# Attention block: three-slot query staging ring, reordered layer-norm and query-weight splits in the prologue, and one merged causal-mask matmul per score bank

A Trainium2 kernel in raw Bass, reviewed for correctness before it was run.

## The reference

~~~python
import numpy as np
import jax
import jax.numpy as jnp
def _softmax(x, axis=-1):
    return jax.nn.softmax(x, axis=axis)
def _gelu(x):
    return jax.nn.gelu(x, approximate=True)
def _silu(x):
    return jax.nn.silu(x)
def _sigmoid(x):
    return jax.nn.sigmoid(x)
def _layernorm(x, axis=-1, eps=1e-05):
    m = jnp.mean(x, axis=axis, keepdims=True)
    v = jnp.var(x, axis=axis, keepdims=True)
    return (x - m) / jnp.sqrt(v + eps)
def _scatter_add(tgt, idx, src, axis=0):
    return tgt.at[idx].add(src)
def _segment_sum(src, seg, n):
    return jax.ops.segment_sum(src, seg, n)
kernel_name = 'mk_macaron_d1_jaxref_r8_e11100'
def setup_inputs(seed: int=0):
    np.random.seed(seed)
    _w = jnp.asarray
    def _L0_attn_setup():
        import jax, jax.numpy as jnp
        import numpy as np
        N_HEADS = 16
        D_HEAD = 128
        D_MODEL = 256
        MAXLEN = 256
        key = jax.random.key(seed)
        ks = jax.random.split(key, 9)
        b, t = (2, 256)
        hd = N_HEADS * D_HEAD
        init = 0.02
        return {'x': jax.random.normal(ks[0], (b, t, D_MODEL), dtype=jnp.float32), 'Wq': jax.random.normal(ks[1], (D_MODEL, hd), dtype=jnp.float32) * init, 'bq': jnp.zeros((hd,), dtype=jnp.float32), 'Wk': jax.random.normal(ks[2], (D_MODEL, hd), dtype=jnp.float32) * init, 'bk': jnp.zeros((hd,), dtype=jnp.float32), 'Wv': jax.random.normal(ks[3], (D_MODEL, hd), dtype=jnp.float32) * init, 'bv': jnp.zeros((hd,), dtype=jnp.float32), 'Wo': jax.random.normal(ks[4], (hd, D_MODEL), dtype=jnp.float32) * init, 'bo': jnp.zeros((D_MODEL,), dtype=jnp.float32)}
    _L0_attn_in = _L0_attn_setup()
    def _L0_ffn_setup():
        import jax, jax.numpy as jnp
        import numpy as np
        B, S, D = (4, 512, 256)
        E, K, I, J = (8, 2, 176, 704)
        CAP_FACTOR = 1.25
        STD = 0.02
        def _moe_routed(x_flat, router, w_up_gate, w_down):
            T, d = x_flat.shape
            logits = jnp.einsum('td,de->te', x_flat, router)
            topk_logits, sel = jax.lax.top_k(logits, K)
            cw = jax.nn.softmax(topk_logits, axis=-1).astype(x_flat.dtype)
            C = int(np.ceil(T * K / E * CAP_FACTOR))
            e_flat = sel.reshape(-1)
            oh = jax.nn.one_hot(e_flat, E, dtype=jnp.int32)
            pos_all = jnp.cumsum(oh, axis=0) - oh
            pos = jnp.take_along_axis(pos_all, e_flat[:, None], axis=1)[:, 0]
            valid = pos < C
            safe_pos = jnp.where(valid, pos, C)
            tok = jnp.repeat(jnp.arange(T), K)
            buf = jnp.zeros((E, C, d), x_flat.dtype).at[e_flat, safe_pos].set(x_flat[tok], mode='drop')
            gate_up = jnp.einsum('ecd,edm->ecm', buf, w_up_gate)
            gate, up = jnp.split(gate_up, [I], axis=-1)
            h = jax.nn.silu(gate) * up
            out_buf = jnp.einsum('eci,eid->ecd', h, w_down)
            gathered = out_buf[e_flat, jnp.minimum(safe_pos, C - 1)]
            gathered = gathered * valid[:, None].astype(x_flat.dtype)
            w = cw.reshape(-1)
            y = jnp.zeros((T, d), x_flat.dtype).at[tok].add(w[:, None] * gathered)
            return y
        def _shared_mlp(x_flat, shared_w_up_gate, shared_w_down):
            gu = jnp.einsum('td,dm->tm', x_flat, shared_w_up_gate)
            gate, up = jnp.split(gu, [J], axis=-1)
            return jnp.einsum('tm,md->td', jax.nn.silu(gate) * up, shared_w_down)
        key = jax.random.key(seed)
        kx, kr, ku, kd, ksu, ksd = jax.random.split(key, 6)
        x = jax.random.normal(kx, (B, S, D), dtype=jnp.float32)
        router = STD * jax.random.truncated_normal(kr, -3, 3, (D, E), dtype=jnp.float32)
        w_up_gate = STD * jax.random.truncated_normal(ku, -3, 3, (E, D, 2 * I), dtype=jnp.float32)
        w_down = STD * jax.random.truncated_normal(kd, -3, 3, (E, I, D), dtype=jnp.float32)
        shared_w_up_gate = STD * jax.random.truncated_normal(ksu, -3, 3, (D, 2 * J), dtype=jnp.float32)
        shared_w_down = STD * jax.random.truncated_normal(ksd, -3, 3, (J, D), dtype=jnp.float32)
        return {'x': x, 'router': router, 'w_up_gate': w_up_gate, 'w_down': w_down, 'shared_w_up_gate': shared_w_up_gate, 'shared_w_down': shared_w_down}
    _L0_ffn_in = _L0_ffn_setup()
    _d = {'L0_attn_x': _L0_attn_in['x'], 'L0_attn_Wq': _L0_attn_in['Wq'], 'L0_attn_bq': _L0_attn_in['bq'], 'L0_attn_Wk': _L0_attn_in['Wk'], 'L0_attn_bk': _L0_attn_in['bk'], 'L0_attn_Wv': _L0_attn_in['Wv'], 'L0_attn_bv': _L0_attn_in['bv'], 'L0_attn_Wo': _L0_attn_in['Wo'], 'L0_attn_bo': _L0_attn_in['bo'], 'L0_ffn_router': _L0_ffn_in['router'], 'L0_ffn_w_up_gate': _L0_ffn_in['w_up_gate'], 'L0_ffn_w_down': _L0_ffn_in['w_down'], 'L0_ffn_shared_w_up_gate': _L0_ffn_in['shared_w_up_gate'], 'L0_ffn_shared_w_down': _L0_ffn_in['shared_w_down']}
    _x0 = _d['L0_attn_x']
    _d['L0_attn_x'] = jax.random.normal(jax.random.fold_in(jax.random.key(seed), 1), (8, 256, 256), dtype=_x0.dtype)
    del _x0
    return _d
def reference(L0_attn_x, L0_attn_Wq, L0_attn_bq, L0_attn_Wk, L0_attn_bk, L0_attn_Wv, L0_attn_bv, L0_attn_Wo, L0_attn_bo, L0_ffn_router, L0_ffn_w_up_gate, L0_ffn_w_down, L0_ffn_shared_w_up_gate, L0_ffn_shared_w_down):
    def _L0_attn_ref(x, Wq, bq, Wk, bk, Wv, bv, Wo, bo):
        import jax, jax.numpy as jnp
        import numpy as np
        N_HEADS = 16
        D_HEAD = 128
        D_MODEL = 256
        MAXLEN = 256
        b, t, _ = x.shape
        h, dh = (N_HEADS, D_HEAD)
        scale = 1.0 / np.sqrt(dh).astype(np.float32)
        q = (x @ Wq + bq).reshape(b, h, t, dh)
        k = (x @ Wk + bk).reshape(b, t, h, dh).transpose(0, 2, 3, 1)
        v = (x @ Wv + bv).reshape(b, t, h, dh).transpose(0, 2, 1, 3)
        logits = jnp.einsum('bhtd,bhds->bhts', q, k) * scale
        mask = jnp.triu(jnp.full((t, t), -jnp.inf, dtype=x.dtype), k=1)
        weights = jax.nn.softmax(logits + mask, axis=-1)
        out = jnp.einsum('bhts,bhsd->bhtd', weights, v)
        out = out.transpose(0, 2, 1, 3).reshape(b, t, h * dh)
        return out @ Wo + bo
    def _L0_ffn_ref(x, router, w_up_gate, w_down, shared_w_up_gate, shared_w_down):
        import jax, jax.numpy as jnp
        import numpy as np
        B, S, D = (4, 512, 256)
        E, K, I, J = (8, 2, 176, 704)
        CAP_FACTOR = 1.25
        STD = 0.02
        def _moe_routed(x_flat, router, w_up_gate, w_down):
            T, d = x_flat.shape
            logits = jnp.einsum('td,de->te', x_flat, router)
            topk_logits, sel = jax.lax.top_k(logits, K)
            cw = jax.nn.softmax(topk_logits, axis=-1).astype(x_flat.dtype)
            C = int(np.ceil(T * K / E * CAP_FACTOR))
            e_flat = sel.reshape(-1)
            oh = jax.nn.one_hot(e_flat, E, dtype=jnp.int32)
            pos_all = jnp.cumsum(oh, axis=0) - oh
            pos = jnp.take_along_axis(pos_all, e_flat[:, None], axis=1)[:, 0]
            valid = pos < C
            safe_pos = jnp.where(valid, pos, C)
            tok = jnp.repeat(jnp.arange(T), K)
            buf = jnp.zeros((E, C, d), x_flat.dtype).at[e_flat, safe_pos].set(x_flat[tok], mode='drop')
            gate_up = jnp.einsum('ecd,edm->ecm', buf, w_up_gate)
            gate, up = jnp.split(gate_up, [I], axis=-1)
            h = jax.nn.silu(gate) * up
            out_buf = jnp.einsum('eci,eid->ecd', h, w_down)
            gathered = out_buf[e_flat, jnp.minimum(safe_pos, C - 1)]
            gathered = gathered * valid[:, None].astype(x_flat.dtype)
            w = cw.reshape(-1)
            y = jnp.zeros((T, d), x_flat.dtype).at[tok].add(w[:, None] * gathered)
            return y
        def _shared_mlp(x_flat, shared_w_up_gate, shared_w_down):
            gu = jnp.einsum('td,dm->tm', x_flat, shared_w_up_gate)
            gate, up = jnp.split(gu, [J], axis=-1)
            return jnp.einsum('tm,md->td', jax.nn.silu(gate) * up, shared_w_down)
        b, s, d = x.shape
        x_flat = x.reshape(b * s, d)
        routed = _moe_routed(x_flat, router, w_up_gate, w_down)
        shared = _shared_mlp(x_flat, shared_w_up_gate, shared_w_down)
        return (routed + shared).reshape(b, s, d)
    x = L0_attn_x
    x = x + 0.5 * _L0_ffn_ref(_layernorm(x, axis=-1), L0_ffn_router, L0_ffn_w_up_gate, L0_ffn_w_down, L0_ffn_shared_w_up_gate, L0_ffn_shared_w_down)
    x = x + _L0_attn_ref(_layernorm(x, axis=-1), L0_attn_Wq, L0_attn_bq, L0_attn_Wk, L0_attn_bk, L0_attn_Wv, L0_attn_bv, L0_attn_Wo, L0_attn_bo)
    x = x + 0.5 * _L0_ffn_ref(_layernorm(x, axis=-1), L0_ffn_router, L0_ffn_w_up_gate, L0_ffn_w_down, L0_ffn_shared_w_up_gate, L0_ffn_shared_w_down)
    return x
_drawn_inputs = setup_inputs
def setup_inputs(seed=0):
    import zlib
    import numpy as np
    out = dict(_drawn_inputs(seed))
    spreads = {'L0_attn_bq': (0.0, 0.8),
     'L0_attn_bk': (0.0, 0.8),
     'L0_attn_bv': (0.0, 0.1),
     'L0_attn_bo': (0.0, 0.1)}
    factors = {'L0_attn_Wq': 8.0,
     'L0_attn_Wk': 8.0,
     'L0_ffn_router': 7.106,
     'L0_ffn_w_up_gate': 6.032,
     'L0_ffn_w_down': 6.03}
    for name, (base, spread) in spreads.items():
        noise = np.random.default_rng([zlib.crc32(name.encode()), seed]).standard_normal(out[name].shape)
        drawn = base * np.exp(spread * noise) if base else spread * noise
        out[name] = jnp.asarray(drawn.astype(out[name].dtype))
    for name, factor in factors.items():
        out[name] = (out[name] * factor).astype(out[name].dtype)
    return out
~~~

## The kernel before

This version passed the check below.

Parts that the change does not touch are left out, as marked.

~~~python
from contextlib import ExitStack
import concourse.bass as bass
from concourse import mybir
P = 128
F32 = mybir.dt.float32
F32R = mybir.dt.float32r
BF16 = mybir.dt.bfloat16
U32 = mybir.dt.uint32
ALU = mybir.AluOpType
ACT = mybir.ActivationFunctionType
AX_X = mybir.AxisListType.X
LN_EPS = 1e-5
MASKED = -3.0e38
CHUNK = 512
CT = CHUNK // P
CAP_FACTOR = 1.25
TOP_K = 2
D_HEAD = 128
class Split:
    def __init__(self, ctx, nc, name, shape):
        self.hi = ctx.enter_context(nc.sbuf_tensor(name + "_hi", shape, F32R))
        self.lo = ctx.enter_context(nc.sbuf_tensor(name + "_lo", shape, F32R))
def matmul3(nc, out, stationary, moving, first, last, **kw):
# ... lines 24 to 26 left out
    return nc.tensor.matmul(out, s_lo, m_hi, start=False, stop=last, **kw)
def pair(split, *at):
    return split.hi[at], split.lo[at]
def sub_rounded(eng, out_lo, full, hi):
# ... lines 31 to 40 left out
class Consts:
    def __init__(self, ctx, nc, n_experts):
        sb = lambda name, shape, dt: ctx.enter_context(nc.sbuf_tensor(name, shape, dt))
# ... lines 44 to 52 left out
    def build(self, pool, sem):
        E = self.expert_id.shape[1]
# ... lines 55 to 77 left out
class Sems:
    def __init__(self, nc):
        self.nc, self.all = nc, []
    def new(self, name):
        self.all.append(self.nc.alloc_semaphore(name))
# ... lines 83 to 86 left out
class LayerNorm:
    def __init__(self, ctx, sems, nc, tag, D, n_xn, xn_ctx=None):
        sb = lambda name, shape: ctx.enter_context(nc.sbuf_tensor(tag + name, shape, F32))
# ... lines 90 to 93 left out
        self.xn = [(xn_ctx or ctx).enter_context(nc.sbuf_tensor(f"{tag}xn{u}", [P, CT, D], F32)) for u in range(n_xn)]
# ... lines 95 to 101 left out
        self.KD = D // P
    def moments(self, dve, X, c):
        u = c % 2
        for a in range(CT):
# ... lines 106 to 112 left out
        dve.tensor_scalar(self.var_eps[u][:], self.mean_var[u][:, :, 1], LN_EPS, None,
                          ALU.add).then_inc(self.s_step, 1)
    def normalise(self, dve, X, c):
        u = c % 2
        if c >= len(self.xn):
# ... lines 118 to 123 left out
        ins.then_inc(self.s_xn, 1)
    def inverse_root(self, pool, consts, c):
        pool.wait_ge(self.s_step, 3 * c + 3)
        pool.tensor_tensor(self.rstd[c % 2][:], self.var_eps[c % 2][:], consts.minus_half[:],
# ... lines 128 to 147 left out
def ffn_block(sems, nc, tag, ps, C, X, w, x_in, out, xbuf, ybuf, fill_xbuf):
    D, E = w["router"].shape
    I = w["w_down"].shape[1]
    J = w["shared_w_down"].shape[0]
    NT = X.shape[1]
    T = NT * P
    NCH = NT // CT
    KD = D // P
    CAP = -(-int(T * TOP_K * CAP_FACTOR) // E)
    ST = CAP // P
    assert CAP % P == 0 and KD == 2 and NCH % 2 == 0
    JF, JR = J // P, J % P
    NJ = JF + 1
    IR = I - P
    UPW = 2 * P + 64 + IR
    HALF = CAP // 2
    NOSLOT = 4 * E * CAP
    UPS = 2 * NJ - 1
    GB = 8
    HS = 3
    SUG = NJ // 2
    with ExitStack() as ctx:
        sb = lambda name, shape, dt=F32: ctx.enter_context(nc.sbuf_tensor(tag + name, shape, dt))
        sem = lambda name: sems.new(tag + name)
        ln = LayerNorm(ctx, sems, nc, tag, D, NCH)
        XT = Split(ctx, nc, tag + "xT", [P, KD, T])
        raw_up = sb("raw_up", [P, KD, 2 * J])
        raw_dn = sb("raw_down", [P, NJ, D])
        SU = Split(ctx, nc, tag + "sh_up", [P, KD, 2 * J])
        SD = Split(ctx, nc, tag + "sh_down", [P, NJ, D])
        raw_r = sb("raw_router", [P, KD, E])
        RT = sb("router", [P, KD, 64], F32R)
        H = Split(ctx, nc, tag + "hidden", [P, HS * CHUNK])
        SG = sb("silu", [P, 2, CHUNK])
        HF = sb("prod", [P, 2, CHUNK])
        SILU0 = sb("silu_of_0", [P, 1])
        LT = sb("logitsT", [64, 2, CHUNK])
        LG = sb("logits", [P, CT, E])
        TOP = sb("top8", [P, CT, 8])
        IX = sb("top8_ix", [P, CT, 8], U32)
        IXF = sb("expert_of", [P, TOP_K, CT])
        OH = [sb(f"onehot{u}", [P, TOP_K * CT, E]) for u in range(2)]
        BASE = [sb(f"slot_base{u}", [P, TOP_K * CT]) for u in range(2)]
        M = [sb(f"chosen{u}", [P, CT, E], BF16) for u in range(2)]
        CARRY = [sb(f"carry{c}", [P, E], BF16) for c in range(NCH)]
        MS = sb("chosen_sum", [P, E])
        PK = sb("pos", [P, TOP_K * CT])
        POS = sb("onehot_pos", [P, TOP_K * CT, E])
        OVER = sb("over", [P, TOP_K * CT])
        SLOT = sb("slot", [P, TOP_K * CT])
        SCI = [sb(f"scatter_ix{c}", [P, TOP_K * CT], U32) for c in range(NCH)]
        GIX = sb("gather_ix_all", [P, NCH, TOP_K * CT], U32)
        VALID = sb("valid", [P, NCH, TOP_K * CT])
        GAP = sb("gap", [P, NCH, CT])
        CW = sb("combine_w", [P, NCH, TOP_K * CT])
        G = sb("gathered", [P, GB, TOP_K, D])
        raw_wu = sb("raw_wu", [P, KD, UPW])
        raw_wd = sb("raw_wd", [P, 2, D])
        WU = Split(ctx, nc, tag + "ex_up", [P, KD, UPW])
        WD = Split(ctx, nc, tag + "ex_down", [P, 2, D])
        XE = sb("ex_rows", [P, ST, D])
        XET = Split(ctx, nc, tag + "ex_xT", [P, KD, CAP])
        OE = sb("ex_out", [P, ST, D])
# ... lines 211 to 241 left out
        EH = [[m[:, i * CAP:(i + 1) * CAP] for i in range(2)] for m in (H.hi, H.lo)]
# ... lines 243 to 245 left out
        TG = [(0, 2), (2, 2), (4, 1)]
        EOB = (7, 3, 0, 1, 2)
        assert ST == 5
        TPB, LTB, LGB, POB = (6, 4, 6, 6), (6, 4, 6, 6), (7, 5, 7, 7), (6, 7, 6, 6)
# ... lines 250 to 307 left out
        def _(sp):
# ... lines 309 to 327 left out
            if fill_xbuf:
# ... lines 329 to 331 left out
                for z in range(2):
                    sp.dma_start(xbuf[z * half * P:(z + 1) * half * P, :].rearrange("(p r) d -> p r d", p=P),
                                 C.zeros[:, None, :].broadcast_to([P, half, D])).then_inc(s_fill, 16)
            def load_up(e):
                src = w["w_up_gate"][bass.ds(e, 1), :, :].rearrange("a (k p) n -> p (a k) n", p=P)
                for dst, at, n in ((0, 0, P), (P, I, P), (2 * P, P, IR), (2 * P + 64, I + P, IR)):
                    sp.dma_start(raw_wu[:, :, dst:dst + n], src[:, :, at:at + n]).then_inc(s_ewu, 16)
            def load_down(e):
                src = w["w_down"][bass.ds(e, 1), :, :].rearrange("a i d -> (a i) d")
# ... lines 341 to 368 left out
        def _(pool):
            open_at_one(pool, s_oe_free)
            if fill_xbuf:
                C.build(pool, s_const)
                pool.wait_ge(s_const, 3)
            nc.gpsimd.memset(raw_wu[:, :, 2 * P:UPW], 0.0).then_inc(s_ex_pad, 1)
            nc.gpsimd.memset(raw_wd[:, 1, :], 0.0).then_inc(s_ex_pad, 1)
            ln.inverse_root(nc.gpsimd, C, 0)
            ln.inverse_root(nc.gpsimd, C, 1)
# ... lines 378 to 382 left out
            pool.wait_ge(s_sd_hi, 2)
            sub_rounded(nc.gpsimd, SD.lo[:, 0:JF, :], raw_dn[:, 0:JF, :], SD.hi[:, 0:JF, :]).then_inc(s_sd_lo, 1)
            sub_rounded(nc.gpsimd, SD.lo[0:JR, JF, :], raw_dn[0:JR, JF, :], SD.hi[0:JR, JF, :]).then_inc(s_sd_lo, 1)
            ln.inverse_root(nc.gpsimd, C, 2)
            up_lo(2)
            if fill_xbuf:
                pool.wait_ge(s_fill, 32)
            for c in range(NCH):
                pool.wait_ge(s_slot, 1 + 5 * c + 5)
                for k in range(TOP_K):
                    for a in range(CT):
                        z = k * CT + a
                        nc.gpsimd.indirect_dma_start(
                            out=xbuf, out_offset=bass.IndirectOffsetOnAxis(ap=SCI[c][:, z:z + 1], axis=0),
                            in_=ln.xn[c][:, a, :], in_offset=None,
                            bounds_check=E * CAP - 1, oob_is_err=False).then_inc(s_scat[c], 16)
                if c == 0:
                    ln.inverse_root(nc.gpsimd, C, 3)
            def weights_up(e):
                pool.wait_ge(s_ewu_hi, e + 1)
                sub_rounded(nc.gpsimd, WU.lo[:], raw_wu[:], WU.hi[:]).then_inc(s_ewu_lo, 1)
            def expert(e):
                pool.wait_ge(s_ewd_hi, e + 1)
                sub_rounded(nc.gpsimd, WD.lo[:], raw_wd[:], WD.hi[:]).then_inc(s_ewd_lo, 1)
                if not isinstance(e, int):
                    weights_up(e + 1)
# ... lines 409 to 414 left out
            for t in range(NT):
                wait_past(pool, s_comb, 2 * (t // 2 * 2 - GB + 2))
                for k in range(TOP_K):
                    nc.gpsimd.indirect_dma_start(
                        out=G[:, t % GB, k, :], out_offset=None, in_=ybuf,
                        in_offset=bass.IndirectOffsetOnAxis(ap=GIX[:, t // CT, k * CT + t % CT:k * CT + t % CT + 1], axis=0),
                        bounds_check=E * CAP - 1, oob_is_err=True).then_inc(s_gat[t % GB], 16)
        @block.scalar
        def _(act):
# ... lines 424 to 515 left out
        def _(dve):
            open_at_one(dve, s_eprod, s_ehlo, s_ext_lo, s_slot)
            def moments(c):
                if x_in is not None:
                    dve.wait_ge(s_x[c], 16)
                ln.moments(nc.vector, X, c)
            def rank(c, u):
# ... lines 523 to 539 left out
                nc.vector.tensor_tensor(OH[u][:], C.expert_id[:, None, :].broadcast_to([P, TOP_K * CT, E]),
                                        ixf[:, :, None].broadcast_to([P, TOP_K * CT, E]), ALU.is_equal).then_inc(s_rank, 1)
                dve.wait_ge(s_rank, 6 * c + 5)
                nc.vector.tensor_tensor(M[u][:], OH[u][:, 0:CT, :], OH[u][:, CT:2 * CT, :], ALU.add).then_inc(s_chosen, 1)
# ... lines 544 to 548 left out
            def slots(c, u):
                dve.wait_ge(s_pos, c + 1)
                pos = bank(POB[c], CT * E).rearrange("p (a e) -> p a e", e=E)
                nc.vector.tensor_tensor(POS[:].rearrange("p (k a) e -> p k a e", a=CT),
                                        OH[u][:].rearrange("p (k a) e -> p k a e", a=CT),
                                        pos[:, None, :, :].broadcast_to([P, TOP_K, CT, E]), ALU.mult).then_inc(s_slot, 1)
                dve.wait_ge(s_slot, 1 + 5 * c + 1)
                nc.vector.tensor_reduce(PK[:], POS[:], AX_X, ALU.add).then_inc(s_slot, 1)
# ... lines 557 to 815 left out
def attention_block(sems, nc, tag, ps, C, X, io):
    T, D = X.shape[1] * P, X.shape[2]
    HD = io["L0_attn_Wq"].shape[1]
    NB, S = io["L0_attn_x"].shape[0:2]
    NH = HD // D_HEAD
    KD = D // P
    HG = 4
    NG = NH // HG
    NPAIR = NB // 2
    NW = 2
    SL = HG * NW
    RG = NPAIR // NW
    NR = NG * RG
    GW = HG * D_HEAD
    NCH = T // CHUNK
    SCALE = 1.0 / float(D_HEAD) ** 0.5
    assert 2 * S == CHUNK == GW and S == 2 * P and KD == 2 and NCH == NPAIR and D == 2 * P
    with ExitStack() as ctx:
        sb = lambda name, shape, dt=F32: ctx.enter_context(nc.sbuf_tensor(tag + name, shape, dt))
        sem = lambda name: sems.new(tag + name)
        setup = ExitStack()
        ln = LayerNorm(ctx, sems, nc, tag, D, 2, setup)
        RQ = setup.enter_context(nc.sbuf_tensor(tag + "raw_q", [P, 2, KD, CHUNK], F32))
        setup.close()
        V = Split(ctx, nc, tag + "v", [P, CT, GW])
        XT = Split(ctx, nc, tag + "xT", [P, KD, T])
        XV = Split(ctx, nc, tag + "xT_pair", [P, KD, CHUNK])
        RK = sb("raw_k", [P, HG, KD, D_HEAD])
        RV = sb("raw_v", [P, KD, GW])
        RO = sb("raw_o", [P, HG, D])
        WQ = Split(ctx, nc, tag + "wq", [P, KD, HD])
        WK = Split(ctx, nc, tag + "wk", [P, HG, KD, D_HEAD])
        WV = Split(ctx, nc, tag + "wv", [P, KD, GW])
        WO = Split(ctx, nc, tag + "wo", [P, HG, D])
        BIAS = sb("bias", [P, 3, NH])
        BROW = sb("bias_rows", [3 * NH, P])
        BO = sb("bo", [P, D])
        Q = Split(ctx, nc, tag + "q", [P, NW, 2, HG * S])
        QF = sb("q_full", [P, 2, CHUNK])
        K = Split(ctx, nc, tag + "k", [P, CHUNK])
        PR = sb("weights", [P, 2, 2, 3 * P])
        PT = Split(ctx, nc, tag + "weightsT", [P, 2, 3 * P])
        O = Split(ctx, nc, tag + "headT", [P, CHUNK])
        MX = sb("max", [P, 2, 3])
        NM = sb("neg_max", [P, 2, 2])
        SUM = sb("sum", [P, 2, 2])
        RS = sb("rsum", [P, 2, 2, 2])
        s_bo_in = sem("bo_in")
        s_bias, s_bt, s_bcol = sem("bias_in"), sem("biasT_psum"), sem("bias_cols")
        s_rk = [sem(f"raw_k_in{j}") for j in range(HG)]
        s_wq_in = [sem(f"wq_in{u}") for u in range(2)]
# ... lines 867 to 877 left out
        s_pt_hi, s_pt_lo = sem("weightsT_hi"), sem("weightsT_lo")
        s_pr, s_pr_hi, s_pr_lo = sem("proj_psum"), sem("proj_hi"), sem("proj_lo")
        s_qf = sem("q_full")
        s_eh = sem("out_steps")
        s_ya = sem("y_added")
        bank = lambda b, n=CHUNK: ps[:, b * CHUNK:b * CHUNK + n]
        SB, TB, YB, PB = (0, 1), (2, 3), 4, 6
        LNB = (4, 0, 2, 4)
        QB = HD // D_HEAD
        QT = S // QB
        NQ = QB * 2 * NW * HG * QT // CHUNK
        QC = QB // NQ
        NPR = 2 * SL + NW * CT + NQ
        QR = HD // CHUNK
        assert NPR % 2 == 0 and NW == 2 and NQ == 2 * QR
        def key_tile(d, s, first=False):
            return NQ + NPR * d + 2 * s + CT * ((s > 0) + (s > HG)) + (first and s == 0)
        def query_tile(d):
            return 1 if isinstance(d, int) and d == 0 else key_tile(d - 1, SL - 1) + 1
        def head_tile(d, s, last=False):
            if s < SL - 1:
                return key_tile(d, s) + 1
            return key_tile(d, s) + (0 if last else 1 + NQ)
        def value_tile(d, w):
            return key_tile(d, w * HG) + 2
        bank_of = lambda m: PB + m % 2
        def head_of(d, s):
            if s < 0:
                return ((d - 1) // RG) * HG + HG - 1
            if s == SL:
                return ((d + 1) // RG) * HG
            return (d // RG) * HG + s % HG
        q_quarter = lambda r: slice(r * CHUNK, (r + 1) * CHUNK)
        q_full = lambda r: QF[:, r % 2, :].rearrange("p (c b i) -> p c b i", c=QC, b=2 * NW)
        q_cols = lambda q, r: q[:].rearrange("p w b (i c) -> p c (w b) i", c=QB)[:, r * QC:(r + 1) * QC]
        block = ctx.enter_context(nc.Block())
        @block.sync
        def _(sp):
            def load_k(g, j):
                sp.dma_start(RK[:, j, :, :], io["L0_attn_Wk"][:, bass.ds(g * GW + j * D_HEAD, D_HEAD)]
                             .rearrange("(k p) n -> p k n", p=P)).then_inc(s_rk[j], 16)
            def load_v(g):
                sp.dma_start(RV[:], io["L0_attn_Wv"][:, bass.ds(g * GW, GW)]
                             .rearrange("(k p) n -> p k n", p=P)).then_inc(s_rv, 16)
            def load_o(g):
                sp.dma_start(RO[:], io["L0_attn_Wo"][bass.ds(g * GW, GW), :]
                             .rearrange("(h p) n -> p h n", p=P)).then_inc(s_ro, 16)
            def load_pair(p):
                cols = bass.ds(p * CHUNK, CHUNK)
                for to, at in ((XV.hi, XT.hi), (XV.lo, XT.lo)):
                    sp.dma_start(to[:].bitcast(F32), at[:, :, cols].bitcast(F32)).then_inc(s_xv, 16)
            def load_q(r):
                sp.dma_start(RQ[:, r % 2, :, :], io["L0_attn_Wq"][:, q_quarter(r)]
# ... lines 931 to 938 left out
            load_v(0)
            sp.dma_start(BO[:], io["L0_attn_bo"][None, :].broadcast_to([P, D])).then_inc(s_bo_in, 16)
            load_o(0)
            for r in range(2, QR):
# ... lines 943 to 947 left out
            def next_pairs(g, n):
                for p in range(n):
                    sp.wait_ge(s_pr, value_tile(RG * g + p // NW, p % NW) + CT)
                    sp.wait_ge(ln.s_lo, 2 * NCH)
                    load_pair((p + 1) % NPAIR)
# ... lines 953 to 961 left out
            next_pairs(NG - 1, NPAIR - 1)
            sp.wait_ge(s_xv, 32 * NW * NR)
        @block.gpsimd
        def _(pool):
            def split(dst_hi, dst_lo, raw, sem, count):
                nc.gpsimd.tensor_copy(dst_hi, raw).then_inc(sem, 1)
                pool.wait_ge(sem, count + 1)
                sub_rounded(nc.gpsimd, dst_lo, raw, dst_hi).then_inc(sem, 1)
            def split_k(g, j):
                hold(pool, s_rk[j], 16 * (g + 1))
# ... lines 972 to 974 left out
                split(WV.hi[:], WV.lo[:], RV[:], s_wv, 2 * g)
            def split_o(g, j):
                hold(pool, s_ro, 16 * (g + 1))
                split(WO.hi[:, j], WO.lo[:, j], RO[:, j], s_wo, 2 * (HG * g + j))
            def norms(n, u):
                hold(pool, s_rs, 2 * n + 1)
                for t, cols in enumerate((slice(0, P), slice(P, 3 * P))):
                    nc.gpsimd.tensor_scalar(PR[:, u, 0, cols], PR[:, u, 0, cols], RS[:, u, 0, t:t + 1], None,
                                            ALU.mult).then_inc(s_norm[0], 1)
            ln.inverse_root(nc.gpsimd, C, 0)
            ln.inverse_root(nc.gpsimd, C, 1)
            split_k(0, 0)
            ln.inverse_root(nc.gpsimd, C, 2)
            ln.inverse_root(nc.gpsimd, C, 3)
            for r in range(QR // 2, QR):
                pool.wait_ge(s_wq_hi, r + 1)
                sub_rounded(nc.gpsimd, WQ.lo[:, :, q_quarter(r)], RQ[:, r % 2, :, :], WQ.hi[:, :, q_quarter(r)]
                            ).then_inc(s_wq_lo_late, 1)
            split_k(0, 1)
            split_v(0)
            split_k(0, 2)
            split_k(0, 3)
            def add_bo(c):
                pool.wait_ge(s_bo_in, 16)
                pool.wait_ge(ln.s_xn, c + 1)
                x = X[:, c * CT:(c + 1) * CT, :]
                nc.gpsimd.tensor_tensor(x, x, BO[:, None, :].broadcast_to([P, CT, D]), ALU.add).then_inc(s_bo, 1)
            def group(g, first, last):
                n0 = HG * NPAIR * g
                for j in range(HG):
                    norms(n0 + j, j % 2)
# ... lines 1006 to 1015 left out
                for j in range(HG):
                    n = n0 + HG * (NPAIR - 1) + j
                    norms(n, j % 2)
                    if not last:
                        split_k(g + 1, j)
                        if j == 2:
                            split_v(g + 1)
                        if j == HG - 1:
                            pool.wait_ge(s_eh, HG + n - 2)
                            split_o(g + 1, 0)
            group(0, True, False)
            with pool.Fori(1, NG - 1) as g:
                group(g, False, False)
            group(NG - 1, False, True)
        @block.scalar
        def _(act):
            def split_q(r):
                act.wait_ge(s_wq_in[r % 2], 16 * (r // 2 + 1))
                nc.scalar.activation(WQ.hi[:, :, q_quarter(r)], RQ[:, r % 2, :, :], ACT.Copy).then_inc(s_wq_hi, 1)
            split_q(0)
            split_q(1)
            ln.split_hi(nc, act, XT, ps, 0, LNB[0])
            ln.split_hi(nc, act, XT, ps, 1, LNB[1])
            act.wait_ge(s_bcol, 1)
            def weightsT(n):
                for b in range(2):
                    act.wait_ge(s_pt, 2 * n + b + 1)
                    nc.scalar.activation(PT.hi[:, b, :], bank(TB[b], 3 * P), ACT.Copy).then_inc(s_pt_hi, 1)
            def exps(n, u, b):
                if b == 0:
                    if not (isinstance(n, int) and n < 2):
                        act.wait_ge(s_pt, 2 * n - 2)
                    hold(act, s_nm, n + 1)
                for t, cols in enumerate((slice(0, P), slice(P, 3 * P))):
                    src = bank(SB[b], 3 * P)[:, cols]
                    nc.scalar.activation(PR[:, u, b, cols], src, ACT.Exp, bias=NM[:, b, t:t + 1], scale=SCALE,
                                         accum_out=SUM[:, b, t:t + 1]).then_inc(s_exp, 1)
# ... lines 1053 to 1060 left out
            def queries(d):
                for r in range(NQ):
                    act.wait_ge(s_qf, NQ * d + r + 1)
                    nc.scalar.activation(q_cols(Q.hi, r), q_full(r), ACT.Copy).then_inc(s_pr_hi, 1)
                    if isinstance(d, int) and d == 0 and r < QR // 2:
                        split_q(QR // 2 + r)
            def head(m, b, h):
                hold(act, s_pr, m + 1)
# ... lines 1069 to 1073 left out
            def round(d, first, last):
                for s in range(SL):
                    n = SL * d + s
                    if s % HG == 1:
                        values(d, s // HG, (2,))
                    if not (first and s == 0):
                        weightsT(n - 1)
                    exps(n, s % 2, 0)
                    if s % HG == 1:
                        values(d, s // HG, (3,))
                    if not (last and s == SL - 1):
                        keys(key_tile(d, s, first), bank_of(key_tile(0, s, first)), head_of(d, s + 1))
                    exps(n, s % 2, 1)
                    if s % HG:
                        norms(n, s % 2)
                    if s == SL - 1 and not last:
                        queries(d + 1)
                    if not (first and s == 0):
                        head(head_tile(d, s, last), bank_of(head_tile(0, s, last)), head_of(d, s - 1))
                    if s % HG == 0:
# ... lines 1094 to 1098 left out
            ln.split_hi(nc, act, XT, ps, 3, LNB[3])
            round(0, True, False)
            with act.Fori(1, NR - 1) as d:
                round(d, False, False)
            round(NR - 1, False, True)
            weightsT(SL * NR - 1)
            m = head_tile(NR - 1, SL - 1, True) + 1
            head(m, bank_of(m), NH - 1)
        @block.vector
        def _(dve):
            def split_q(r):
                dve.wait_ge(s_wq_hi, r + 1)
                sub_rounded(nc.vector, WQ.lo[:, :, q_quarter(r)], RQ[:, r % 2, :, :], WQ.hi[:, :, q_quarter(r)]
                            ).then_inc(s_wq_lo, 1)
            ln.moments(nc.vector, X, 0)
            ln.moments(nc.vector, X, 1)
            ln.normalise(nc.vector, X, 0)
            ln.normalise(nc.vector, X, 1)
            split_q(0)
            split_q(1)
            dve.wait_ge(s_bt, 1)
            nc.vector.tensor_copy(BIAS[:].rearrange("p z h -> p (z h)"), bank(TB[0], 3 * NH)).then_inc(s_bcol, 1)
            dve.wait_ge(s_bcol, 1)
            ln.split_lo(nc, dve, XT, ps, 0, LNB[0])
            ln.split_lo(nc, dve, XT, ps, 1, LNB[1])
            ln.moments(nc.vector, X, 2)
            ln.moments(nc.vector, X, 3)
            def weightsT(n):
                for b in range(2):
                    dve.wait_ge(s_pt_hi, 2 * n + b + 1)
                    sub_rounded(nc.vector, PT.lo[:, b, :], bank(TB[b], 3 * P), PT.hi[:, b, :]).then_inc(s_pt_lo, 1)
            def maxes(n):
                dve.wait_ge(s_sc, n + 1)
                nc.vector.tensor_reduce(MX[:], ps[:, 0:2 * CHUNK].rearrange("p (b n) -> p b n", b=2)[:, :, 0:3 * P]
                                        .rearrange("p b (t s) -> p b t s", s=P), AX_X, ALU.max).then_inc(s_mx, 1)
                dve.wait_ge(s_mx, 2 * n + 1)
                nc.vector.tensor_tensor(MX[:, :, 1], MX[:, :, 1], MX[:, :, 2], ALU.max).then_inc(s_mx, 1)
                dve.wait_ge(s_mx, 2 * n + 2)
                nc.vector.tensor_scalar(NM[:], MX[:, :, 0:2], -SCALE, None, ALU.mult).then_inc(s_nm, 1)
            def sums(n, u, b):
                dve.wait_ge(s_exp, 4 * n + 2 * b + 2)
                nc.vector.reciprocal(RS[:, u, b, :], SUM[:, b, :]).then_inc(s_rs, 1)
            def biased_lo(m, lo, b, bias, hi):
                dve.wait_ge(s_pr_hi, m + 1)
                nc.vector.scalar_tensor_tensor(out=lo, in0=bank(b), scalar=bias, in1=hi.bitcast(F32),
                                               op0=ALU.add, op1=ALU.subtract).then_inc(s_pr_lo, 1)
            def query_bias(d, r):
                m = query_tile(d) + r
                dve.wait_ge(s_pr, m + 1)
                if not (isinstance(d, int) and d == 0 and r == 0):
                    dve.wait_ge(s_pr_lo, m - 1)
                nc.vector.tensor_tensor(QF[:, r % 2, :].rearrange("p (c t) -> p c t", c=QC),
                                        bank(bank_of(query_tile(0) + r)).rearrange("p (c t) -> p c t", c=QC),
                                        BIAS[:, 0, r * QC:(r + 1) * QC, None].broadcast_to([P, QC, CHUNK // QC]),
                                        ALU.add).then_inc(s_qf, 1)
            def queries(d):
                query_bias(d, 0)
                for r in range(NQ):
                    if r < NQ - 1:
                        query_bias(d, r + 1)
                    dve.wait_ge(s_pr_hi, query_tile(d) + r + 1)
                    sub_rounded(nc.vector, q_cols(Q.lo, r), q_full(r), q_cols(Q.hi, r)).then_inc(s_pr_lo, 1)
                    if isinstance(d, int) and d == 0 and r in (2, 4):
                        ln.normalise(nc.vector, X, 1 + r // 2)
            def head(m, b, h):
                biased_lo(m, O.lo[:], b, BIAS[:, 2, bass.ds(h, 1)], O.hi[:])
            def values(d, w, tiles):
                for a in tiles:
                    dve.wait_ge(s_pr_hi, value_tile(d, w) + a + 1)
                    sub_rounded(nc.vector, V.lo[:, a, :], bank(bank_of(value_tile(0, w) + a)), V.hi[:, a, :]
                                ).then_inc(s_pr_lo, 1)
            def add_y(it):
                if isinstance(it, int) and it == 0:
                    dve.wait_ge(s_bo, NCH)
                dve.wait_ge(s_eh, HG + HG * (it + 1))
                x = X[:, bass.ds((it % NPAIR) * CT, CT), :].rearrange("p c d -> p (c d)")
# ... lines 1175 to 1177 left out
            def round(d, first, last):
                for s in range(SL):
                    n = SL * d + s
                    maxes(n)
                    if s % HG == 1:
                        values(d, s // HG, (2,))
                    if not (first and s == 0):
                        weightsT(n - 1)
                    sums(n, s % 2, 0)
                    if s % HG == 1:
                        values(d, s // HG, (3,))
                    if not (last and s == SL - 1):
                        keys(key_tile(d, s, first), bank_of(key_tile(0, s, first)), head_of(d, s + 1))
                    sums(n, s % 2, 1)
                    if s == SL - 1 and not last:
                        queries(d + 1)
                    if s % HG == 1 and not (first and s == 1):
                        add_y(NW * d + s // HG - 1)
                    if not (first and s == 0):
                        head(head_tile(d, s, last), bank_of(head_tile(0, s, last)), head_of(d, s - 1))
                    if s % HG == 0:
# ... lines 1199 to 1202 left out
            ln.split_lo(nc, dve, XT, ps, 3, LNB[3])
            round(0, True, False)
            with dve.Fori(1, NR - 1) as d:
                round(d, False, False)
            round(NR - 1, False, True)
            weightsT(SL * NR - 1)
            m = head_tile(NR - 1, SL - 1, True) + 1
            head(m, bank_of(m), NH - 1)
            add_y(NW * NR - 1)
        @block.tensor
        def _(pe):
            open_at_one(pe, *[s_eh] * HG)
            pe.wait_ge(s_bias, 48)
            nc.tensor.transpose(bank(TB[0], 3 * NH), BROW[:], C.ident[0:3 * NH, 0:3 * NH]).then_inc(s_bt, 1)
            ln.transpose(nc, pe, C, ps, 0, LNB[0])
            ln.transpose(nc, pe, C, ps, 1, LNB[1])
            def scores(n, w, j, count):
                pe.wait_ge(s_pr_lo, count)
                if not (isinstance(n, int) and n == 0):
                    pe.wait_ge(s_exp, 4 * n)
                for b in range(2):
                    q = lambda t: pair(Q, slice(None), w, b, slice(j * S + t * P, j * S + (t + 1) * P))
                    k = lambda t: pair(K, slice(None), slice(b * S, b * S + (t + 1) * P))
                    for t in range(2):
                        at = SB[b] * CHUNK + t * P
                        o, width = ps[:, at:at + (t + 1) * P], (t + 1) * P
                        matmul3(nc, o, q(t), k(t), True, False)
                        ins = nc.tensor.matmul(o[:, width - P:width], C.ident_bf[:], C.causal[:], start=False, stop=True)
                ins.then_inc(s_sc, 1)
            def keys(m, b, j, p):
                if not (isinstance(m, int) and m == 0):
                    pe.wait_ge(s_pr_lo, m - 1)
                for k in range(KD):
                    ins = matmul3(nc, bank(b), pair(WK, slice(None), j, k),
                                  pair(XT, slice(None), k, bass.ds(p * CHUNK, CHUNK)), k == 0, k == KD - 1)
                ins.then_inc(s_pr, 1)
            def queries(d):
                group, pairs = d // RG, d % RG
                xt = [a[:].rearrange("p k (q b g i) -> p k q b g i", q=RG, b=2 * NW, g=NG) for a in (XT.hi, XT.lo)]
                for r in range(NQ):
                    m = query_tile(d) + r
                    if isinstance(d, int) and d == 0 and r % 2 == 0:
                        if r < QR:
                            pe.wait_ge(s_wq_lo, r // 2 + 1)
                        else:
                            pe.wait_ge(s_wq_lo_late, r // 2 + 1 - QR // 2)
                    if r >= 2:
                        pe.wait_ge(s_qf, NQ * d + r - 1)
                    elif not (isinstance(d, int) and d == 0 and r == 0):
                        pe.wait_ge(s_pr_lo, m - 1)
                    width = CHUNK // QC
                    for c in range(QC):
                        o = bank(bank_of(query_tile(0) + r))[:, c * width:(c + 1) * width]
                        col = (r * QC + c) * P
                        for k in range(KD):
                            moving = tuple(a[:, k, bass.ds(pairs, 1), :, bass.ds(group, 1), :] for a in xt)
# ... lines 1259 to 1262 left out
            def head(n, j, m, b):
                pe.wait_ge(s_pt_lo, 2 * n + 2)
                pe.wait_ge(s_pr_lo, m - 1)
                for z in range(2):
                    v = lambda t: pair(V, slice(None), 2 * z + t, slice(j * D_HEAD, (j + 1) * D_HEAD))
                    o = bank(b)[:, z * S:(z + 1) * S]
                    matmul3(nc, o, v(0), pair(PT, slice(None), z, slice(0, S)), True, False)
                    ins = matmul3(nc, o[:, P:S], v(1), pair(PT, slice(None), z, slice(S, 3 * P)), False, True)
                ins.then_inc(s_pr, 1)
            def values(d, w, tiles):
                pe.wait_ge(s_xv, 32 * (NW * d + w + 1))
                for a in tiles:
                    m = value_tile(d, w) + a
                    pe.wait_ge(s_pr_lo, m - 1)
                    for k in range(KD):
                        ins = matmul3(nc, bank(bank_of(value_tile(0, w) + a)), pair(XV, slice(None), k, slice(a * P, (a + 1) * P)),
                                      pair(WV, slice(None), k), k == 0, k == KD - 1)
                    ins.then_inc(s_pr, 1)
            def transposes(n, u):
                if not (isinstance(n, int) and n == 0):
                    pe.wait_ge(s_pt_lo, 2 * n)
                for b in range(2):
# ... lines 1285 to 1289 left out
            def outputs(n, j, m):
                pe.wait_ge(s_pr_lo, m + 1)
                for a in range(CT):
                    o = ps[:, YB * CHUNK + a * D:YB * CHUNK + (a + 1) * D]
# ... lines 1294 to 1296 left out
            def round(d, first, last):
                g = d // RG
                for s in range(SL):
# ... lines 1300 to 1318 left out
                    if not (first and s < 2):
                        if j == 2 and not (first and s == 2):
                            pe.wait_ge(s_ya, NW * d + w)
                        pe.wait_ge(s_wo, 2 * ((g if s >= 2 else (d - 1) // RG) * HG + (s - 2) % HG + 1))
                        outputs(n - 2, (s - 2) % HG, head_tile(d, s - 1) if s else head_tile(d - 1, SL - 1))
                    if j == 1:
                        pe.wait_ge(s_pr_lo, value_tile(d, w) + CT)
                    if not (first and s == 0):
                        head(n - 1, (s - 1) % HG, head_tile(d, s, last), bank_of(head_tile(0, s, last)))
# ... lines 1328 to 1346 left out
def macaron(nc, io, out):
    x = io["L0_attn_x"].rearrange("b t d -> (b t) d")
    T, D = x.shape
    w = {k: io["L0_ffn_" + k] for k in ("router", "w_up_gate", "w_down", "shared_w_up_gate", "shared_w_down")}
    E = w["router"].shape[1]
    CAP = -(-int(T * TOP_K * CAP_FACTOR) // E)
    o = out.rearrange("b t d -> (b t) d")
    xbuf = nc.dram_tensor("expert_in", (E * CAP, D), F32, kind="Internal").ap()
    ybuf = nc.dram_tensor("expert_out", (E * CAP, D), F32, kind="Internal").ap()
    with ExitStack() as ctx:
        ps = ctx.enter_context(nc.psum_tensor("ps", [P, 8 * CHUNK], F32))
        X = ctx.enter_context(nc.sbuf_tensor("x", [P, T // P, D], F32))
        C = Consts(ctx, nc, E)
# ... lines 1360 to 1364 left out
_INS = ["L0_attn_x", "L0_attn_Wq", "L0_attn_bq", "L0_attn_Wk", "L0_attn_bk", "L0_attn_Wv", "L0_attn_bv",
        "L0_attn_Wo", "L0_attn_bo", "L0_ffn_router", "L0_ffn_w_up_gate", "L0_ffn_w_down",
        "L0_ffn_shared_w_up_gate", "L0_ffn_shared_w_down"]
def kernel(**inputs):
# ... lines 1369 to 1374 left out
    for name in _INS:
        a = _np.ascontiguousarray(inputs[name])
        arrays["in_" + name] = a
        io[name] = nc.dram_tensor("in_" + name, a.shape, _mybir.dt.from_np(a.dtype), kind="ExternalInput").ap()
    out = nc.dram_tensor("out", arrays["in_L0_attn_x"].shape, _mybir.dt.float32, kind="ExternalOutput").ap()
# ... lines 1380 to 1383 left out
~~~

## The change

The change shortens the attention prologue and loosens the query pipeline. `QF` grows from two to three slots so that the vector engine can run two query tiles ahead of the high/low split. The statistics of chunks 2 and 3 and the second query-weight split leave the path to the first keys and queries and fill gaps later. In the scores, the two causal-mask matmuls per bank become one strided matmul with a broadcast mask, and only the first matmul in the bank carries `start`.

~~~diff
--- before.py
+++ after.py
@@ -850,9 +850,10 @@
         BIAS = sb("bias", [P, 3, NH])
         BROW = sb("bias_rows", [3 * NH, P])
         BO = sb("bo", [P, D])
         Q = Split(ctx, nc, tag + "q", [P, NW, 2, HG * S])
-        QF = sb("q_full", [P, 2, CHUNK])
+        QS = 3
+        QF = sb("q_full", [P, QS, CHUNK])
         K = Split(ctx, nc, tag + "k", [P, CHUNK])
         PR = sb("weights", [P, 2, 2, 3 * P])
         PT = Split(ctx, nc, tag + "weightsT", [P, 2, 3 * P])
         O = Split(ctx, nc, tag + "headT", [P, CHUNK])
@@ -907,9 +908,9 @@
             if s == SL:
                 return ((d + 1) // RG) * HG
             return (d // RG) * HG + s % HG
         q_quarter = lambda r: slice(r * CHUNK, (r + 1) * CHUNK)
-        q_full = lambda r: QF[:, r % 2, :].rearrange("p (c b i) -> p c b i", c=QC, b=2 * NW)
+        q_full = lambda r: QF[:, r % QS, :].rearrange("p (c b i) -> p c b i", c=QC, b=2 * NW)
         q_cols = lambda q, r: q[:].rearrange("p w b (i c) -> p c (w b) i", c=QB)[:, r * QC:(r + 1) * QC]
         block = ctx.enter_context(nc.Block())
         @block.sync
         def _(sp):
@@ -983,14 +984,13 @@
                                             ALU.mult).then_inc(s_norm[0], 1)
             ln.inverse_root(nc.gpsimd, C, 0)
             ln.inverse_root(nc.gpsimd, C, 1)
             split_k(0, 0)
-            ln.inverse_root(nc.gpsimd, C, 2)
-            ln.inverse_root(nc.gpsimd, C, 3)
             for r in range(QR // 2, QR):
                 pool.wait_ge(s_wq_hi, r + 1)
                 sub_rounded(nc.gpsimd, WQ.lo[:, :, q_quarter(r)], RQ[:, r % 2, :, :], WQ.hi[:, :, q_quarter(r)]
                             ).then_inc(s_wq_lo_late, 1)
+                ln.inverse_root(nc.gpsimd, C, r)
             split_k(0, 1)
             split_v(0)
             split_k(0, 2)
             split_k(0, 3)
@@ -1032,11 +1032,11 @@
             def split_q(r):
                 act.wait_ge(s_wq_in[r % 2], 16 * (r // 2 + 1))
                 nc.scalar.activation(WQ.hi[:, :, q_quarter(r)], RQ[:, r % 2, :, :], ACT.Copy).then_inc(s_wq_hi, 1)
             split_q(0)
-            split_q(1)
             ln.split_hi(nc, act, XT, ps, 0, LNB[0])
             ln.split_hi(nc, act, XT, ps, 1, LNB[1])
+            split_q(1)
             act.wait_ge(s_bcol, 1)
             def weightsT(n):
                 for b in range(2):
                     act.wait_ge(s_pt, 2 * n + b + 1)
@@ -1114,16 +1114,14 @@
             ln.moments(nc.vector, X, 1)
             ln.normalise(nc.vector, X, 0)
             ln.normalise(nc.vector, X, 1)
             split_q(0)
-            split_q(1)
             dve.wait_ge(s_bt, 1)
             nc.vector.tensor_copy(BIAS[:].rearrange("p z h -> p (z h)"), bank(TB[0], 3 * NH)).then_inc(s_bcol, 1)
             dve.wait_ge(s_bcol, 1)
             ln.split_lo(nc, dve, XT, ps, 0, LNB[0])
             ln.split_lo(nc, dve, XT, ps, 1, LNB[1])
-            ln.moments(nc.vector, X, 2)
-            ln.moments(nc.vector, X, 3)
+            split_q(1)
             def weightsT(n):
                 for b in range(2):
                     dve.wait_ge(s_pt_hi, 2 * n + b + 1)
                     sub_rounded(nc.vector, PT.lo[:, b, :], bank(TB[b], 3 * P), PT.hi[:, b, :]).then_inc(s_pt_lo, 1)
@@ -1144,23 +1142,26 @@
                                                op0=ALU.add, op1=ALU.subtract).then_inc(s_pr_lo, 1)
             def query_bias(d, r):
                 m = query_tile(d) + r
                 dve.wait_ge(s_pr, m + 1)
-                if not (isinstance(d, int) and d == 0 and r == 0):
-                    dve.wait_ge(s_pr_lo, m - 1)
-                nc.vector.tensor_tensor(QF[:, r % 2, :].rearrange("p (c t) -> p c t", c=QC),
+                if r >= QS:
+                    dve.wait_ge(s_pr_lo, m - QS + 1)
+                nc.vector.tensor_tensor(QF[:, r % QS, :].rearrange("p (c t) -> p c t", c=QC),
                                         bank(bank_of(query_tile(0) + r)).rearrange("p (c t) -> p c t", c=QC),
                                         BIAS[:, 0, r * QC:(r + 1) * QC, None].broadcast_to([P, QC, CHUNK // QC]),
                                         ALU.add).then_inc(s_qf, 1)
             def queries(d):
                 query_bias(d, 0)
+                query_bias(d, 1)
                 for r in range(NQ):
-                    if r < NQ - 1:
-                        query_bias(d, r + 1)
+                    if r < NQ - 2:
+                        query_bias(d, r + 2)
                     dve.wait_ge(s_pr_hi, query_tile(d) + r + 1)
                     sub_rounded(nc.vector, q_cols(Q.lo, r), q_full(r), q_cols(Q.hi, r)).then_inc(s_pr_lo, 1)
-                    if isinstance(d, int) and d == 0 and r in (2, 4):
-                        ln.normalise(nc.vector, X, 1 + r // 2)
+                    if isinstance(d, int) and d == 0 and r < 2:
+                        ln.moments(nc.vector, X, 2 + r)
+                    if isinstance(d, int) and d == 0 and r in (3, 5):
+                        ln.normalise(nc.vector, X, 2 + r // 5)
             def head(m, b, h):
                 biased_lo(m, O.lo[:], b, BIAS[:, 2, bass.ds(h, 1)], O.hi[:])
             def values(d, w, tiles):
                 for a in tiles:
@@ -1224,11 +1225,12 @@
                     q = lambda t: pair(Q, slice(None), w, b, slice(j * S + t * P, j * S + (t + 1) * P))
                     k = lambda t: pair(K, slice(None), slice(b * S, b * S + (t + 1) * P))
                     for t in range(2):
                         at = SB[b] * CHUNK + t * P
-                        o, width = ps[:, at:at + (t + 1) * P], (t + 1) * P
-                        matmul3(nc, o, q(t), k(t), True, False)
-                        ins = nc.tensor.matmul(o[:, width - P:width], C.ident_bf[:], C.causal[:], start=False, stop=True)
+                        matmul3(nc, ps[:, at:at + (t + 1) * P], q(t), k(t), t == 0, False, skip_group_check=True)
+                    o = bank(SB[b], 4 * P).rearrange("p (t s) -> p t s", s=2 * P)[:, :, 0:P]
+                    ins = nc.tensor.matmul(o, C.ident_bf[:], C.causal[:, None, :].broadcast_to([P, 2, P]),
+                                           start=False, stop=True, skip_group_check=True)
                 ins.then_inc(s_sc, 1)
             def keys(m, b, j, p):
                 if not (isinstance(m, int) and m == 0):
                     pe.wait_ge(s_pr_lo, m - 1)
~~~

## The check

The check is the build for the chip, then a run in the instruction-level simulator with its race detector on. The run must end, and the outputs must be finite and agree with the reference within bounds. The ways it can end:

A. it passes
B. a data race: two accesses to the same memory (SBUF, PSUM or DRAM) that nothing orders, a PSUM bank conflict among them
C. a semaphore race: a wait that different increments can meet, or an increment or clear that is not ordered with a wait and can change what the wait sees
D. deadlock or hang: instructions wait on each other for ever, whether the build finds the cycle, the simulator stops, or the run times out
E. NaN or inf turns up in an output or on the way
F. wrong values: finite, but they differ from the reference by more than the check allows
G. a read of memory that was never written or still holds another tile's data, or an access out of bounds
H. the build refuses the kernel: no space, an operand or instruction that the hardware rules do not allow, or a check of the builder such as low-precision accumulation
I. the chip stops the program with an error

## The review, before the run

Sizes: HD=2048, CHUNK=512, NQ=8, QC=2, QR=4, NPR=32, SL=8, NR=8.

**Score accumulation, banks 0 and 1.**
- Tile t=0 occupies columns 0:128 and t=1 occupies 128:384. The diagonal blocks are therefore 0:128 and 256:384.
- `bank(SB[b], 4 * P)` viewed as `[P, 2, 256][:, :, 0:P]` gives exactly those blocks, and the mask is broadcast to the same `[P, 2, P]` shape.
- Only t=0 now sets `start`. The Trainium skill's "PSUM — Partial Sum Buffer" says a starting matmul clears the written-bits of the whole 2 KiB bank over its quadrants. The first t=1 matmul therefore overwrites 128:384, its later terms add, and the mask adds on set bits.
- Columns 128:256 never receive a `stop`, but they did not in the old code either.
- `outputs` keeps two 256-column groups open per bank across heads, so it must already rely on this idiom.
- The final `ins` is still bank 1's mask matmul. `s_sc` therefore still covers both banks, and `s_exp >= 4 * n` still guards reuse.

**QF ring.**
- `query_bias(d, r)` writes slot r%3. For r>=3 it waits for `s_pr_lo >= m - 2`, which means tile m-3 is done, the last user of that slot.
- That `sub_rounded` itself waited for `s_pr_hi`, so ACT's read is finished too.
- In loop iteration r, `query_bias(r+2)` needs sub r-1, which was issued just before. There is no self-wait.
- Calls are 0, 1, then 2..7, so `s_qf` still gains 8 per d.
- For r<3 with d>0, the slots were last used by r=6, 7 and 5 of the previous d. PE's r=0 tile waits `s_pr_lo >= m - 1` before raising `s_pr`, and DVE waits for that, so reuse is ordered through PE.
- PE bank reuse still waits `s_qf >= NQ * d + r - 1`. Tile r+2 needs only bias r, so the deeper lookahead closes no cycle.

**Prologue at d=0.**
- ACT keeps `split_q` in order 0, 1, 2, 3, so `s_wq_hi` counts hold. DVE `split_q(1)` still precedes PE's r=2 wait on `s_wq_lo >= 2`.
- Pool waits `s_wq_hi >= 3`, which ACT supplies after query 0. It then runs `WQ.lo` quarter 2 and `inverse_root(2)`, which needs `s_step >= 9` from DVE iteration 0.
- Next comes `s_wq_hi >= 4`, quarter 3, then `inverse_root(3)`, which needs `s_step >= 12` from DVE iteration 1.
- PE tiles 4 and 6 need those quarters. DVE reaches biases 4 and 6 in iterations 2 and 4, after both moments.
- `2 + r // 5` gives chunks 2 and 3 at r=3 and r=5, after their inverse roots can finish.
- `moments(2)` reuses parity-0 statistics after `normalise(0)`; `add_bo(c)` still waits for `s_xn`.
- V reuses the memory of `xn` and `RQ`. The late `RQ` reads finish before PE's query tiles 4 and 6, hence before any value tile.

**Space.** `QF` adds 2 KiB per partition. The listed attention tensors plus X come to about 200 KiB. Constants and statistics add a few KiB, against the 208 KiB that "SBUF — State Buffer" gives as usable. It is tight but should fit.

**Numerics.** Terms and dtypes are the same. Operand broadcast and a strided PSUM output are ordinary access patterns.

**Least trusted.** The omitted PE lines around `queries` and the prologue are the weakest place. `normalise(2)` now follows `query_bias(5)`. If PE transposed chunk 2 between query tiles 3 and 5, the engines would wait on each other. ACT and DVE run their chunk-3 splits just before `round(0)`, which suggests that the PE transposes come after `queries(0)`. A similar small doubt covers the omitted SP loads. `load_q(3)` now depends on a later `split_q(1)`, so the bias loads must precede it.

Chances: A 82%, B 4%, C 1%, D 6%, E 1%, F 2%, G 1%, H 3%, I 0%.
Forecast: A.

## The result

The version passed the check.

## An earlier try

An earlier version of this change deadlocked:

~~~text
DeadlockException: Deadlock detected!
simulate(): machine quiescent with 16 timeline(s) still parked — deadlock:
  core 0 I-2496: parked on SemWait { wait: SyncWait { sync_type: semaphore, id: 100, ant_name: Some("at_ln_step"), wait_mode: sem_ge_imm, wait_value: Some(12), wait_reg: None }, receive_overhead_ns: 35 }
  core 0 I-2498: parked on DeviceAcquire { device: Engine { engine: Pool, component: WAIT_STAGE }, role: OTHER, parts: DeviceParts { mask: 65535, mode: 0 } }
  core 0 I-2500: parked on DeviceAcquire { device: Engine { engine: Pool, component: WAIT_STAGE }, role: OTHER, parts: DeviceParts { mask: 65535, mode: 0 } }
  core 0 I-2502: parked on DeviceAcquire { device: Engine { engine: Pool, component: WAIT_STAGE }, role: OTHER, parts: DeviceParts { mask: 65535, mode: 0 } }
  core 0 I-3041: parked on SemWait { wait: SyncWait { sync_type: semaphore, id: 139, ant_name: Some("at_q_full"), wait_mode: sem_ge_imm, wait_value: Some(5), wait_reg: None }, receive_overhead_ns: 8 }
  core 0 I-3043: parked on DeviceAcquire { device: Engine { engine: Activation, component: WAIT_STAGE }, role: OTHER, parts: DeviceParts { mask: 65535, mode: 0 } }
[cut]
~~~

From that version to this one:

~~~diff
--- before.py
+++ after.py
@@ -979,24 +979,23 @@
                 split(WO.hi[:, j], WO.lo[:, j], RO[:, j], s_wo, 2 * (HG * g + j))
             def norms(n, u):
                 hold(pool, s_rs, 2 * n + 1)
                 for t, cols in enumerate((slice(0, P), slice(P, 3 * P))):
                     nc.gpsimd.tensor_scalar(PR[:, u, 0, cols], PR[:, u, 0, cols], RS[:, u, 0, t:t + 1], None,
                                             ALU.mult).then_inc(s_norm[0], 1)
             ln.inverse_root(nc.gpsimd, C, 0)
             ln.inverse_root(nc.gpsimd, C, 1)
             split_k(0, 0)
-            ln.inverse_root(nc.gpsimd, C, 2)
-            ln.inverse_root(nc.gpsimd, C, 3)
             for r in range(QR // 2, QR):
                 pool.wait_ge(s_wq_hi, r + 1)
                 sub_rounded(nc.gpsimd, WQ.lo[:, :, q_quarter(r)], RQ[:, r % 2, :, :], WQ.hi[:, :, q_quarter(r)]
                             ).then_inc(s_wq_lo_late, 1)
+                ln.inverse_root(nc.gpsimd, C, r)
             split_k(0, 1)
             split_v(0)
             split_k(0, 2)
             split_k(0, 3)
             def add_bo(c):
                 pool.wait_ge(s_bo_in, 16)
                 pool.wait_ge(ln.s_xn, c + 1)
                 x = X[:, c * CT:(c + 1) * CT, :]
                 nc.gpsimd.tensor_tensor(x, x, BO[:, None, :].broadcast_to([P, CT, D]), ALU.add).then_inc(s_bo, 1)
@@ -1152,22 +1151,22 @@
                                         ALU.add).then_inc(s_qf, 1)
             def queries(d):
                 query_bias(d, 0)
                 query_bias(d, 1)
                 for r in range(NQ):
                     if r < NQ - 2:
                         query_bias(d, r + 2)
                     dve.wait_ge(s_pr_hi, query_tile(d) + r + 1)
                     sub_rounded(nc.vector, q_cols(Q.lo, r), q_full(r), q_cols(Q.hi, r)).then_inc(s_pr_lo, 1)
-                    if isinstance(d, int) and d == 0 and r in (0, 3):
-                        ln.moments(nc.vector, X, 2 + r // 3)
-                    if isinstance(d, int) and d == 0 and r in (2, 5):
-                        ln.normalise(nc.vector, X, 2 + r // 3)
+                    if isinstance(d, int) and d == 0 and r < 2:
+                        ln.moments(nc.vector, X, 2 + r)
+                    if isinstance(d, int) and d == 0 and r in (3, 5):
+                        ln.normalise(nc.vector, X, 2 + r // 5)
             def head(m, b, h):
                 biased_lo(m, O.lo[:], b, BIAS[:, 2, bass.ds(h, 1)], O.hi[:])
             def values(d, w, tiles):
                 for a in tiles:
                     dve.wait_ge(s_pr_hi, value_tile(d, w) + a + 1)
                     sub_rounded(nc.vector, V.lo[:, a, :], bank(bank_of(value_tile(0, w) + a)), V.hi[:, a, :]
                                 ).then_inc(s_pr_lo, 1)
             def add_y(it):
                 if isinstance(it, int) and it == 0:
@@ -1221,19 +1220,19 @@
             def scores(n, w, j, count):
                 pe.wait_ge(s_pr_lo, count)
                 if not (isinstance(n, int) and n == 0):
                     pe.wait_ge(s_exp, 4 * n)
                 for b in range(2):
                     q = lambda t: pair(Q, slice(None), w, b, slice(j * S + t * P, j * S + (t + 1) * P))
                     k = lambda t: pair(K, slice(None), slice(b * S, b * S + (t + 1) * P))
                     for t in range(2):
                         at = SB[b] * CHUNK + t * P
-                        matmul3(nc, ps[:, at:at + (t + 1) * P], q(t), k(t), True, False)
+                        matmul3(nc, ps[:, at:at + (t + 1) * P], q(t), k(t), t == 0, False, skip_group_check=True)
                     o = bank(SB[b], 4 * P).rearrange("p (t s) -> p t s", s=2 * P)[:, :, 0:P]
                     ins = nc.tensor.matmul(o, C.ident_bf[:], C.causal[:, None, :].broadcast_to([P, 2, P]),
                                            start=False, stop=True, skip_group_check=True)
                 ins.then_inc(s_sc, 1)
             def keys(m, b, j, p):
                 if not (isinstance(m, int) and m == 0):
                     pe.wait_ge(s_pr_lo, m - 1)
                 for k in range(KD):
                     ins = matmul3(nc, bank(b), pair(WK, slice(None), j, k),
~~~

## Which parts matter

Each of these was run through the same check:

- the change without its part at lines 1124 to 1150 (from `ln.moments(nc.vector, X, 2)`) of the kernel before: deadlocked ("DeadlockException: Deadlock detected! / simulate(): machine quiescent with 18 timeline(s) still parked — deadlock: /   core 0 I-2390: parked on SemWait { wait: SyncWait { sync_type: semaphore, id: 117, ant_name: Some("at_wq_lo"), wait_mode: sem_ge_imm, wait_value: Some(2), wait_reg: None }, receive_overhead_ns: 0 }")
- the change without its part at lines 1156 to 1230 (from `for r in range(NQ):`) of the kernel before: deadlocked ("DeadlockException: Deadlock detected! / simulate(): machine quiescent with 20 timeline(s) still parked — deadlock: /   core 0 I-2496: parked on SemWait { wait: SyncWait { sync_type: semaphore, id: 100, ant_name: Some("at_ln_step"), wait_mode: sem_ge_imm, wait_value: Some(9), wait_reg: None }, receive_overhead_ns: 35 }")

## Why

The version passed, and the earlier try shows one dependency that the change had to respect.

**The prologue cycle that the earlier try had.**
- Pool, in code order: `inverse_root(2)` and `inverse_root(3)` stood before the loop that writes quarters 2 and 3 of `WQ.lo`.
- Vector engine: trip r=2 called `query_bias(d, r + 2)`, which is tile 4. `moments(3)` stood later, in trip r=3.
- PE: query tile 4 stands behind `pe.wait_ge(s_wq_lo_late, r // 2 + 1 - QR // 2)`, which is a wait for 1.

`inverse_root(3)` waits for `3 * c + 3` = 12, which `moments(3)` must supply. The vector engine cannot reach it before tile 4, and tile 4 needs the quarter that Pool had not begun. The dump shows `at_ln_step` at 12. It also shows `at_q_full` at 5, which fits ACT waiting for tile 4. The vector and PE links come from the code, since the print is cut.

**Why this version has no such cycle.** Trips 0 and 1 run `moments(2)` and `moments(3)` and need no PE query tile past 3, hence `s_wq_lo >= 2` and no late quarter. Both moments precede bias 4 in trip 2, the first vector wait that needs a late quarter. Pool also writes quarter 2 before `ln.inverse_root(nc.gpsimd, C, r)`, and quarter 3, besides its high part (`s_wq_hi` at 4), needs `moments(2)` but not `moments(3)`. By count, either repair alone would break the printed cycle; not run.

**The runs with a part left out.** Each keeps one half of a move.
- Without lines 1124 to 1150, the vector engine's `split_q(1)` is removed above and not put back below. `s_wq_lo` gets one increment, and a wait for 2 is parked as `at_wq_lo`; PE's wait for 2 cannot be met either.
- Without lines 1156 to 1230, `moments(2)` is gone from the prologue and absent from `queries`. Pool parks on `at_ln_step` at 9.

Neither run isolates the ring or the mask.

**The `QF` ring.** Tile r uses slot r % 3. For r >= 3, `dve.wait_ge(s_pr_lo, m - QS + 1)` asks for tiles up to m-3, the slot's last user. In trip r, bias r+2 therefore needs the low part from trip r-1, which was already issued. The old wait for `m - 1` would need the low part of the same trip, which stands after it, so the vector engine would wait on itself. At d=0, bias 2 has m=3 and would want 2, which only the low part of query tile 0 (m=1) supplies. That slip was not run alone. For r < 3 in later rounds, PE's `s_pr_lo` waits for `m - 1` at query tiles 0 and 1 come before the `s_pr` increments that the biases wait for; tile 2 itself waits on `s_qf` but follows them in PE's order.

**The merged mask.** Tile t=1 occupies columns 128:384, and the mask writes 0:128 and 256:384, the two diagonal blocks. `t == 0` makes the first matmul the only start in the bank. The earlier try passed `True` for both tiles and issued the mask afterwards. On a chip the second start would clear the bits of columns 0:128, so the mask would replace those scores instead of adding. The old order was safe because each mask followed its own tile at once. The earlier try deadlocked, so this failure was not run.

**Not settled.** The lines that transpose chunks 2 and 3 on PE and load late query weights on SP are left out. The pass covers them, but the text does not show what orders them. No run varies `skip_group_check`, the ring depth or ACT's move of `split_q(1)` alone.

## On a chip

The pass does not measure speed, and the merged mask matmul writes a strided PSUM pattern, which the Trainium skill's "PSUM — Partial Sum Buffer" says slows matmuls; whether one such matmul beats two contiguous ones was not run. The single-start accumulation rests on that page's trn2 measurements of the bank-wide clear, and for these exact operands nothing shown was run on a chip.

## The review in hindsight

The forecast was right. The deciding step was the trip-by-trip trace of the prologue. It says that `inverse_root(3)` "needs `s_step >= 12` from DVE iteration 1" and that "DVE reaches biases 4 and 6 in iterations 2 and 4, after both moments." That is the exact order the earlier try lacked, and its dump shows the same value, 12.

The score check was also sound. It worked out the mask's two column blocks and tied correctness to the first tile alone setting `start`, the other point where the earlier try differed.

The ring count is correct: `m - 2` frees tile m-3, and the slots for r < 3 were last used by tiles 6, 7 and 5.

One step is weaker than it sounds: "so it must already rely on this idiom" leans on the `outputs` flags, which are not printed. The conclusion about scores does not need it, because the bank-clear rule already carries it.

The doubt about the transposes of chunk 2 was a fair reservation. The pass closes it without showing the lines.

## What to carry to other kernels

When work is moved later on one engine, list every wait on other engines that its increments feed, then check that no wait between the old place and the new one needs those engines to have moved on. In the earlier try `moments(3)` went behind a query tile that needed Pool, while Pool waited for `moments(3)`. A move has two halves, so check that each producer still runs exactly once: both part-left-out runs parked on a count whose producer had been removed and not put back. When matmuls of several disjoint column ranges in one PSUM bank are finished by a later accumulating matmul, check that in each quadrant they write the first of them carries the start flag and no later one does, because a start clears the bits of the whole bank over the quadrants it writes.
